# A change to a kernel

A Trainium2 kernel in raw Bass. Each change is traced through the code before it is run; then its result is given, and at the end why.

## The inputs

The reference program's inputs, by name, type and shape:

~~~text
L0_attn_x: float32 [4, 1024, 256]
L0_attn_Wq: float32 [256, 256]
L0_attn_bq: float32 [256]
L0_attn_Wk: float32 [256, 256]
L0_attn_bk: float32 [256]
L0_attn_Wv: float32 [256, 256]
L0_attn_bv: float32 [256]
L0_attn_Wo: float32 [256, 256]
L0_attn_bo: float32 [256]
L0_ffn_w_gate: float32 [8, 256]
L0_ffn_W1: float32 [8, 256, 1024]
L0_ffn_b1: float32 [8, 1024]
L0_ffn_W2: float32 [8, 1024, 256]
L0_ffn_b2: float32 [8, 256]
L1_attn_h_filter: float32 [4, 256]
L1_attn_g_filter: float32 [4, 256]
L1_attn_h_synth: float32 [4, 256]
L1_attn_g_synth: float32 [4, 256]
L1_attn_norm_gamma: float32 [256]
L1_attn_norm_beta: float32 [256]
L1_ffn_gate_w: float32 [8, 256]
L1_ffn_w1: float32 [8, 256, 256]
L1_ffn_b1: float32 [8, 256]
L1_ffn_w2: float32 [8, 256, 256]
L1_ffn_b2: float32 [8, 256]
~~~

## The kernel

This version passes the check below. Parts that the changes do not touch are left out, as marked.

~~~python
from collections import namedtuple
from contextlib import ExitStack
import concourse.bass as bass
from concourse import mybir
FP32 = mybir.dt.float32
BF16 = mybir.dt.bfloat16
I32 = mybir.dt.int32
ALU = mybir.AluOpType
ACT = mybir.ActivationFunctionType
AX = mybir.AxisListType
P = 128
B, S, D = 4, 1024, 256
# ... lines 13 to 16 left out
TB = S // P
# ... lines 18 to 236 left out
def stage_attention(nc, a, c):
    KT = TB
    with ExitStack() as stack:
# ... lines 240 to 294 left out
        with nc.Block() as block:
# ... lines 296 to 342 left out
            def _(pool):
# ... lines 344 to 371 left out
                for h in range(2 * B):
                    pool.wait_ge(c.x_loaded[h], 16)
                    nc.gpsimd.tensor_tensor(xin[h][:, :, :], xin[h][:, :, :],
                                            bcast(bo[:, :].unsqueeze(1), [P, TB // 2, D]), ALU.add).then_inc(c.bias_added, 1)
# ... lines 376 to 527 left out
def stage_output(nc, a, c, w2, w2_loaded):
    PAIRS, HB = TB // 2, TB // 2
    with ExitStack() as stack:
# ... lines 531 to 539 left out
        with nc.Block() as block:
# ... lines 541 to 553 left out
            def _(pe):
                keep_awake(nc, c, p_idle, 5)
                pe.wait_ge(c.wo_loaded, 16)
                for i in range(NT // 2):
                    b, s = i // PAIRS, i % PAIRS
# ... lines 559 to 569 left out
            def _(dve):
                for i in range(NT // 2):
                    b, s = i // PAIRS, i % PAIRS
# ... lines 573 to 609 left out
        link(v.scalar_tensor_tensor(out=tmp[:, :], in0=tmp[:, :], scalar=0.25, in1=tmp[:, :],
                                    op0=ALU.mult, op1=ALU.mult))
# ... lines 612 to 618 left out
        link(v.scalar_tensor_tensor(out=c.nmr[:, :], in0=c.mean[:, :], scalar=-1.0, in1=c.rstd[:, :],
                                    op0=ALU.mult, op1=ALU.mult))
# ... lines 621 to 623 left out
def normalised(nc, c, out, i):
    return nc.vector.tensor_scalar(out, c.y[:, bass.ds(i, 1), :].rearrange("p a d -> p (a d)"),
                                   c.rstd[:, bass.ds(i, 1)], c.nmr[:, bass.ds(i, 1)], ALU.mult, ALU.add)
def stage_gate(nc, c, wgate, rows):
    HB, HALVES, BUFS, TURNS = TB // 2, 2 * B, 8, 6
    GROUPS, COLS = 4, TB * P // 4
    with ExitStack() as stack:
        mem = Mem(nc, stack)
        wg = mem.sb("g_w", [P, KC, 32])
        st = [mem.sb(f"g_rows{u}", [P, HB, D]) for u in range(BUFS)]
        xt = [mem.sb(f"g_rows_t{u}", [P, KC, TB * P]) for u in range(2)]
# ... lines 635 to 644 left out
        OWN = HB - 1
# ... lines 646 to 648 left out
        with nc.Block() as block:
# ... lines 650 to 663 left out
            def _(dve):
                def norm(h):
                    wait_from(dve, turned, (h - BUFS) * 2 + 2)
                    wait_from(dve, stored[h % BUFS], h // BUFS * 16)
                    for t in range(OWN):
                        last = normalised(nc, c, st[h % BUFS][:, t, :], h * HB + t)
                    last.then_inc(ready, 1)
                def copy(b):
                    bank = 4 * b + 3
                    dve.wait_ge(turned, bank + 1)
                    nc.vector.tensor_copy(xt[b % 2][:, 1, HB * P:TB * P], p_tr[bank % TURNS][:, :]).then_inc(dve_copied, 1)
                def keep(b):
                    dve.wait_ge(logits_turned, b + 1)
                    nc.vector.tensor_copy(
                        c.logits[:, b * TB * E:(b + 1) * TB * E].rearrange("p (j s e) -> p j s e", j=GROUPS, s=2),
# ... lines 679 to 691 left out
            def _(pe):
                def turn(b):
                    for h in range(2):
                        pe.wait_ge(ready, 2 * b + h + 1)
                        for k in range(KC):
# ... lines 697 to 700 left out
                            for t in range(HB):
# ... lines 702 to 737 left out
            def _(act):
                def norm(h):
                    wait_from(act, turned, (h - BUFS) * 2 + 2)
                    wait_from(act, stored[h % BUFS], h // BUFS * 16)
                    for t in range(OWN, HB):
                        i = h * HB + t
# ... lines 744 to 746 left out
                def copy(b):
                    for i in range(3):
# ... lines 749 to 752 left out
                        nc.scalar.activation(xt[b % 2][:, i % 2, i // 2 * HB * P:(i // 2 + 1) * HB * P],
# ... lines 754 to 1148 left out
def experts_tiles(nc, c, mem, banks, tiles, F, w1, w2, b2, func, rows, sums, w2_loaded, b_loaded):
# ... lines 1150 to 1169 left out
    PAIRS = (tiles - 5) // 2
    def sequence(eng, tile):
        tile(0, 0, 0)
        tile(1, 1, 0)
        with eng.Fori(0, PAIRS) as g:
# ... lines 1175 to 1330 left out
def stage_channels(nc, c, src, w):
    HB, HALVES = TB // 2, B * 2
    with ExitStack() as stack:
# ... lines 1334 to 1339 left out
        PAIRS = [(0, 2), (1, 3), (4, 6), (5, 7)]
        with nc.Block() as block:
            @block.sync
            def _(sp):
                w.load_filters(sp)
                for h in range(HALVES):
                    sp.dma_start(c.y[:, h * HB:(h + 1) * HB, :], rows[:, h * HB:(h + 1) * HB, :])\
# ... lines 1347 to 1352 left out
            def _(dve):
# ... lines 1354 to 1356 left out
                for h in range(HALVES):
                    dve.wait_ge(loaded[h], 16)
                    for i in range(h * HB, (h + 1) * HB):
# ... lines 1360 to 1362 left out
                with dve.Fori(0, B) as b:
                    for t in range(TB):
                        normalised(nc, c, c.x2[:, bass.ds(b * TB + t, 1), :].rearrange("p a d -> p (a d)"),
                                   b * TB + t).then_inc(ready, 1)
            @block.tensor
            def _(pe):
                pe.wait_ge(loaded[HALVES - 2], 16)
                keep_awake(nc, c, p_tr[3], 14)
                for b in range(B):
                    for s, pair in enumerate(PAIRS):
                        pe.wait_ge(ready, b * TB + pair[1] + 1)
                        wait_from(pe, copied, (b - 1) * len(PAIRS) + s + 1)
                        for k in range(KC):
                            for j, t in enumerate(pair):
                                at = (k * 2 + j) * P
                                mm = nc.tensor.transpose(p_tr[s][:, at:at + P],
                                                         c.x2[:, b * TB + t, k * P:(k + 1) * P], c.ident[:, :])
                        mm.then_inc(turned, 1)
            @block.scalar
            def _(act):
# ... lines 1383 to 1385 left out
                with act.Fori(0, B) as b:
                    for s, pair in enumerate(PAIRS):
                        act.wait_ge(turned, b * len(PAIRS) + s + 1)
# ... lines 1389 to 1394 left out
def stage_wavelet(nc, a, c, w):
    with ExitStack() as stack:
# ... lines 1397 to 1414 left out
        order, sums_ready = mem.sem("w_order"), mem.sem("w_sums_ready")
# ... lines 1416 to 1427 left out
        var, root, tmp = [mem.sb("w_" + name, [P, TB]) for name in ("var", "root", "tmp")]
        var_ready, root_ready, scale_ready = mem.sem("w_var_ready"), mem.sem("w_root_ready"), mem.sem("w_scale_ready")
        norm_ready = mem.sem("w_norm_ready")
        shifted = [x[:, :, :, :].rearrange("p c b n -> p (c b n)")[:, 0:NT // 2 * D].rearrange("p (i d) -> p i d", d=D)
                   for x in (c.xe, c.xo)]
        HB = TB // 2
        PAIRS = TB // 2
# ... lines 1435 to 1443 left out
        with nc.Block() as block:
            @block.vector
            def _(dve):
# ... lines 1447 to 1487 left out
                heads = P // HD
                for n in range(B * KC):
                    b, k = n // KC, n % KC
                    last = v.tensor_scalar(zm[:, n, n * heads:(n + 1) * heads], blocks[:, 0:P:HD], z[:, k, b:b + 1], None,
                                           ALU.mult)
                last.then_inc(z_spread, 1)
                for b in range(B):
                    dve.wait_ge(turned, 2 * b + 1)
                    v.tensor_copy(qt[:, b, :, :, :].rearrange("p c j n -> p (c j n)"), banks[2 * b][:, :])\
                        .then_inc(qt_copied, 1)
                for b in range(B):
                    dve.wait_ge(kv_made, b + 1)
                    for k in range(KC):
                        last = v.tensor_tensor(kvm[:, b, k, :], banks[b][:, k * P:(k + 1) * P], blocks[:, :], ALU.mult)
                    last.then_inc(kv_ready, 1)
                dve.wait_ge(den_made, 1)
                link(v.tensor_scalar(den[:, :], banks[4][0:NH, 0:L2], 1e-6, None, ALU.add))
                v.reciprocal(den[:, :], den[:, :]).then_inc(inv_ready, 1)
                dve.wait_ge(syn2_begun, 2 * KC)
                even, odd = part(low1, 1, L2, 2), part(low1, 2, L2, 2)
                for n in range(2):
                    for dst, terms in ((even, EVEN), (odd, ODD)):
                        for k in range(KC):
                            if n + 1 < len(terms):
                                off, t = terms[n + 1]
                                last = add_tap(dst(k), part(high2, off, L2)(k), total(1, t)(k))
                    link(last)
                def attention(b):
                    dve.wait_ge(nd_made, b + 1)
                    dve.wait_ge(inv_copied, b + 1)
                    n = 2 * (b % 2) + 4
                    v.tensor_tensor(al[:, :, b, 1:1 + L2], banks[n][:, :].rearrange("p (c n) -> p c n", c=KC),
                                    inv[b % 2][:, :, :], ALU.mult).then_inc(nd_used, 1)
                    dve.wait_ge(nd_used, b + 1)
                    even, odd = of_batch(low1, b, 1, L2, 2), of_batch(low1, b, 2, L2, 2)
                    for n in range(3):
                        for dst, terms in ((odd, ODD), (even, EVEN)):
                            for k in range(KC):
                                if n < len(terms):
                                    off, t = terms[n]
                                    last = add_tap(dst(k), of_batch(al, b, off, L2)(k), total(0, t)(k))
                        if n < 2:
                            link(last)
                    last.then_inc(syn2_ready, 1)
                def tile(i):
                    dve.wait_ge(tile_made, i + 1)
                    v.tensor_tensor(c.y[:, 2 * i:2 * i + 2, :].rearrange("p a d -> p (a d)"), banks[i % 4][:, :],
                                    c.x2[:, 2 * i:2 * i + 2, :].rearrange("p a d -> p (a d)"), ALU.add)\
                        .then_inc(tile_used, 1)
                    dve.wait_ge(tile_used, i + 1)
                    for j in range(2):
                        last = row_stats(nc, c, 2 * i + j)
                    if i % PAIRS == PAIRS - 1:
                        link(last)
                def shift(b):
                    v.tensor_tensor(shifted[b // 2][:, b % 2 * TB:(b % 2 + 1) * TB, :], c.x2[:, b * TB:(b + 1) * TB, :],
                                    bcast(beta[:, :].unsqueeze(1), [P, TB, D]), ALU.add)
                def variances(b):
                    cut = slice(b * TB, (b + 1) * TB)
                    even, odd = c.six[:, cut, 1], c.six[:, cut, 4]
                    mean = c.mean[:, cut]
                    v.tensor_tensor(var[:, :], c.six[:, cut, 2], c.six[:, cut, 5], ALU.add)
                    v.tensor_tensor(mean, even, odd, ALU.add)
                    link(v.tensor_tensor(tmp[:, :], even, odd, ALU.subtract))
                    v.tensor_scalar(var[:, :], var[:, :], 1.0 / D, 1e-5, ALU.mult, ALU.add)
                    v.tensor_scalar(mean, mean, 0.5, None, ALU.mult)
                    link(v.scalar_tensor_tensor(out=tmp[:, :], in0=tmp[:, :], scalar=0.25, in1=tmp[:, :],
                                                op0=ALU.mult, op1=ALU.mult))
                    v.tensor_tensor(var[:, :], var[:, :], tmp[:, :], ALU.add).then_inc(var_ready, 1)
                def scales(b):
                    cut = slice(b * TB, (b + 1) * TB)
                    mean, rstd, nmr = c.mean[:, cut], c.rstd[:, cut], c.nmr[:, cut]
                    dve.wait_ge(root_ready, b + 1)
                    link(v.reciprocal(rstd, root[:, :]))
                    link(v.tensor_tensor(tmp[:, :], rstd, rstd, ALU.mult))
                    link(v.tensor_tensor(tmp[:, :], tmp[:, :], var[:, :], ALU.mult))
                    link(v.tensor_scalar(tmp[:, :], tmp[:, :], -0.5, 1.5, ALU.mult, ALU.add))
                    link(v.tensor_tensor(rstd, rstd, tmp[:, :], ALU.mult))
                    v.scalar_tensor_tensor(out=nmr, in0=mean, scalar=-1.0, in1=rstd, op0=ALU.mult, op1=ALU.mult)\
                        .then_inc(scale_ready, 1)
# ... lines 1568 to 1574 stand in the diff
                        last = row_stats(nc, c, i)
                    return last
                attention(0)
                attention(1)
                dve.wait_ge(affine_loaded, 32)
                dve.wait_ge(high_made, B * KC)
                shift(0)
                for b in range(B):
                    for i in range(b * PAIRS, (b + 1) * PAIRS):
# ... lines 1584 to 1597 stand in the diff
                roots.vector(dve, c, link)
            @block.scalar
            def _(act):
                def first_tap(dst, src, scalar, sem):
                    nc.scalar.activation(dst, src, ACT.Copy, scale=scalar).then_inc(sem, 1)
                def copy_high1(n):
                    act.wait_ge(high_made, n + 1)
                    b, k = n // KC, n % KC
                    nc.scalar.activation(high1[:, k, b, 1:1 + L1], banks[n % 4][:, :], ACT.Copy)\
                        .then_inc(high_copied, 1)
                def copy_high2(n):
                    act.wait_ge(high2_made, n + 1)
                    b, k = n // KC * 2, n % KC
                    nc.scalar.activation(high2[:, k, b:b + 2, 1:1 + L2],
                                         banks[4 + n][:, :].rearrange("p (b n) -> p b n", b=2), ACT.Copy)\
                        .then_inc(high2_copied, 1)
                def normalise(b):
# ... lines 1615 to 1621 stand in the diff
                            one.then_inc(norm_ready, 1)
                def copy_inv(b):
                    act.wait_ge(nd_made, b + 1)
                    wait_from(act, nd_used, b - 1)
                    nc.scalar.activation(inv[b % 2][:, :, :].rearrange("p c n -> p (c n)"), banks[2 * (b % 2) + 5][:, :],
                                         ACT.Copy).then_inc(inv_copied, 1)
                def begin_low2(k):
                    act.wait_ge(low1_ready, k + 1)
                    first_tap(low2[:, k, :, :], part(low1, 0, L2, 2)(k), tap(0, 0)(k), low2_begun)
                act.wait_ge(loaded, 16)
                first_tap(part(low1, 1, L1)(1), part(c.xo, 0, L1)(1), tap(0, 0)(1), low1_begun)
                copy_high1(0)
                copy_high1(1)
                begin_low2(0)
                copy_high1(2)
                copy_high1(3)
                begin_low2(1)
                copy_high2(0)
                copy_high2(1)
                act.wait_ge(min_ready, 1)
                qf = q[:, :, :, :].rearrange("p c b n -> p (c b n)")
                nc.scalar.activation(qf, qf, ACT.Exp).then_inc(exp_ready, 1)
                copy_high2(2)
                copy_high2(3)
                for b in range(B):
                    act.wait_ge(turned, 2 * b + 2)
                    nc.scalar.activation(htt[:, b, :, :, :].rearrange("p c j n -> p (c j n)"),
                                         banks[2 * b + 1][:, :], ACT.Copy).then_inc(ht_copied, 1)
                act.wait_ge(high2_copied, B // 2 * KC)
                act.wait_ge(sums_ready, 1)
                for k in range(KC):
                    first_tap(part(low1, 1, L2, 2)(k), part(high2, 0, L2)(k), total(1, 0)(k), syn2_begun)
                    first_tap(part(low1, 2, L2, 2)(k), part(high2, 1, L2)(k), total(1, 3)(k), syn2_begun)
                w.diagonals(act, 4, 5, lambda j: total(1, j))
                w.diagonals(act, 9, 5, lambda j: total(0, j))
                copy_high1(4)
                copy_high1(5)
                copy_inv(0)
                copy_inv(1)
                copy_high1(6)
                copy_high1(7)
                copy_inv(2)
                copy_inv(3)
                for b in range(B):
                    normalise(b)
                roots.scalar(act)
            @block.tensor
            def _(pe):
                def make_high1(n):
                    b, k = n // KC, n % KC
                    for j, (src, at) in enumerate(((c.xo, 0), (c.xe, 0), (c.xo, 1), (c.xe, 1))):
                        mm = nc.tensor.matmul(banks[n % 4][:, :], diag[:, k, j, :], src[:, k, b, at:at + L1],
                                              start=(j == 0), stop=(j == 3))
                    mm.then_inc(high_made, 1)
                def numerators(b):
                    pe.wait_ge(kv_ready, b + 1)
                    wait_from(pe, nd_used, b - 1)
                    for k in range(KC):
                        nc.tensor.matmul(banks[2 * (b % 2) + 5][:, k * L2:(k + 1) * L2],
                                         spread[:, (b * KC + k) * P:(b * KC + k + 1) * P], den[:, :], start=True, stop=True)
                    for k in range(KC):
                        mm = nc.tensor.matmul(banks[2 * (b % 2) + 4][:, k * L2:(k + 1) * L2], kvm[:, b, k, :],
                                              q[:, k, b, :], start=True, stop=True)
                    mm.then_inc(nd_made, 1)
                def denominators():
                    pe.wait_ge(z_spread, 1)
                    for n in range(B * KC):
                        mm = nc.tensor.matmul(banks[4][0:NH, 0:L2], zm[:, n, :], q[:, n % KC, n // KC, :],
                                              start=(n == 0), stop=(n == B * KC - 1))
                    mm.then_inc(den_made, 1)
                pe.wait_ge(diag_ready, 1)
                for n in range(4):
                    make_high1(n)
                for n in range(B // 2 * KC):
                    b, k = n // KC * 2, n % KC
                    pe.wait_ge(low1_ready, KC)
                    for j in range(4):
                        mm = nc.tensor.matmul(banks[4 + n][:, :], diag[:, k, j, :],
                                              low1[:, k, b:b + 2, j:j + 2 * L2 - 1:2], start=(j == 0), stop=(j == 3))
                    mm.then_inc(high2_made, 1)
# ... lines 1702 to 1733 left out
                for i in range(NT // 2):
                    b, at = i // PAIRS, i % PAIRS * P
# ... lines 1736 to 1750 left out
class Finish:
# ... lines 1752 to 1754 left out
    def __init__(self, nc, c, mem, src, out):
# ... lines 1756 to 1765 left out
        self.scale_ready = mem.sem("f_scale_ready")
# ... lines 1767 to 1784 left out
    def statistics(self, dve):
        nc, c = self.nc, self.c
        link = Chain(dve, self.order)
        for half in range(2):
# ... lines 1789 to 1810 left out
            nc.vector.scalar_tensor_tensor(out=nmr, in0=mean, scalar=-1.0, in1=rstd, op0=ALU.mult, op1=ALU.mult)\
                .then_inc(self.scale_ready, 1)
        dve.wait_ge(self.scale_ready, 2)
        for h in (4, 5):
            for i in range(h * self.EACH, (h + 1) * self.EACH):
                last = normalised(nc, c, self.rows[:, i, :], i)
            last.then_inc(self.dve_rows, 1)
    def roots_and_rows(self, act):
# ... lines 1819 to 1829 left out
        act.wait_ge(self.scale_ready, 1)
# ... lines 1831 to 1834 left out
        act.wait_ge(self.scale_ready, 2)
# ... lines 1836 to 1839 left out
def build(nc, a, out):
# ... lines 1841 to 1852 left out
    with ExitStack() as stack:
# ... lines 1854 to 1858 left out
        c.nmr = mem.sb("nmr", [P, NT])
# ... lines 1860 to 1864 left out
        with ExitStack() as inner:
# ... lines 1866 to 1871 left out
            c.v = flat[:, 0:half].rearrange("p (n t r) -> p n t r", n=NH, t=TB)
            c.probs = flat[:, half:2 * half].rearrange("p (t s) -> p t s", t=TB)
            c.y = flat[:, half:2 * half].rearrange("p (i d) -> p i d", d=D)
            c.o_t = late[:, 0:BLOCKS * S].rearrange("p (n s) -> p n s", n=BLOCKS)
            with ExitStack() as outer:
# ... lines 1877 to 1890 left out
                with ExitStack() as heads:
# ... lines 1892 to 1898 left out
                    c.xin = [hm.sb(f"c_x{u}", [P, TB // 2, D]) for u in range(2 * B)]
# ... lines 1900 to 1991 left out
~~~

## The check

Each version is built for the chip and then run in the instruction-level simulator with its race detector on. The run must end, and the outputs must be finite and agree with the reference within bounds. A version can fail by a data race, a semaphore race, a deadlock, NaN or inf, wrong values, a read of memory that it has not written, or a refusal by the build. The simulator fills memory that was never written with NaN and refuses most reads of bytes that still belong to an earlier tile.

## Change 1, to the kernel above

~~~diff
--- before.py
+++ after.py
@@ -1568,7 +1568,8 @@
                 def affine(b, h):
                     at, of_half = b * TB + h * HB, (b % 2 * 2 + h) * HB
                     y = c.y[:, at:at + HB, :]
-                    dve.wait_ge(norm_ready, 2 * b + h + 1)
+                    if (b, h) != (B - 1, 0):
+                        dve.wait_ge(norm_ready, 2 * b + h + (b < B - 1))
                     link(v.tensor_tensor(y, y, bcast(gamma[:, :].unsqueeze(1), [P, HB, D]), ALU.mult))
                     link(v.tensor_tensor(y, y, shifted[b // 2][:, of_half:of_half + HB, :], ALU.add))
                     for i in range(at, at + HB):
@@ -1584,14 +1585,16 @@
                         tile(i)
                         if i < B - 1:
                             shift(i + 1)
+                        if b > 0 and i % PAIRS in (1, 2):
+                            affine(b - 1, i % PAIRS - 1)
                     variances(b)
-                    if b > 0:
-                        affine(b - 1, 0)
                     scales(b)
                     if b + 2 < B:
                         attention(b + 2)
-                    if b > 0:
-                        affine(b - 1, 1)
+                dve.wait_ge(scale_ready, B)
+                for j in range((B - 1) * TB, (B - 1) * TB + HB):
+                    last = normalised(nc, c, c.y[:, j, :], j)
+                link(last)
                 for h in range(2):
                     last = affine(B - 1, h)
                 link(last)
@@ -1615,7 +1618,7 @@
                     act.wait_ge(var_ready, b + 1)
                     nc.scalar.activation(root[:, :], var[:, :], ACT.Sqrt).then_inc(root_ready, 1)
                     act.wait_ge(scale_ready, b + 1)
-                    for i in range(b * TB, (b + 1) * TB):
+                    for i in range(b * TB + (HB if b == B - 1 else 0), (b + 1) * TB):
                         one = nc.scalar.activation(c.y[:, i, :], c.y[:, i, :], ACT.Identity,
                                                    scale=c.rstd[:, i:i + 1], bias=c.nmr[:, i:i + 1])
                         if i % HB == HB - 1:
~~~

### Trace

1. The diff, hunk by hunk.
- `affine`: the wait on `norm_ready` is skipped for (3, 0). Elsewhere its value is `2*b + h + (b < B - 1)`. `c.y`, `shifted` and `gamma` accesses are untouched.
- DVE main loop: `affine(b-1, 0)` leaves the gap between `variances(b)` and `scales(b)`, and `affine(b-1, 1)` leaves the end of the trip. Both now run after tiles with `i % PAIRS` 1 and 2. After the loop come a wait on `scale_ready` >= 4, four `normalised` calls on rows 24..27 of `c.y`, and a `link`.
- ACT `normalise`: for b = 3 the loop starts at row 28 instead of 24.

2. Semaphore totals for `norm_ready`. TB = 8, HB = 4, B = 4. ACT increments when `i % HB == HB - 1`.
- b = 0: rows 3 and 7 give 1 and 2.
- b = 1: rows 11 and 15 give 3 and 4.
- b = 2: rows 19 and 23 give 5 and 6.
- b = 3: rows 28..31 give one increment at row 31, so 7.

Waits: affine(0,0) 1, (0,1) 2, (1,0) 3, (1,1) 4, (2,0) 5, (2,1) 6, (3,1) 6+1+0 = 7. The last wait equals the last value that can be reached. The bool adds as an integer. All printed increments come from ACT, whose queue is strict FIFO, so no rival increment can meet a wait early.

3. Placement. PAIRS = 4.
- b = 0: i = 0..3, no affine.
- b = 1: tile(4); tile(5), affine(0,0); tile(6), affine(0,1); tile(7).
- b = 2: affine(1,0) after tile(9), affine(1,1) after tile(10).
- b = 3: affine(2,0) after tile(13), affine(2,1) after tile(14).
- The tail runs affine(3,0) and affine(3,1).

Each of the eight halves runs once.

4. Can the earlier wait deadlock? At tile(5), DVE waits for `norm_ready` >= 1. ACT reaches it through `copy_inv(2)`, `copy_inv(3)`, `var_ready` >= 1, the Sqrt and `scale_ready` >= 1. `copy_inv(3)` needs `nd_made` 4, whose PE position is in left-out lines. The question closes without them: DVE has already passed `dve.wait_ge(root_ready, b + 1)` in scales(0), and `root_ready` is raised by the Sqrt after both copies in ACT program order. From there ACT needs only `scale_ready` >= 1, which scales(0) raises before any tile of b = 1. For b = 2, normalise(1) similarly needs only var_ready 2 and scale_ready 2, both issued in trip 1. For b = 3 it is trip 2's values.

5. Does PE wait on something now delayed behind an affine? PE's tile banks are released by `tile_used`, which `tile(i)` raises before the affine is issued. ACT in normalise(b-1) waits on nothing from PE. The affine therefore delays later tiles but closes no cycle.

6. Does affine(b-1) touch data of the tile in progress? At b = 1, tile(5) writes `c.y` rows 10, 11 and its row_stats cover those. affine(0,0) uses rows 0..3. At b = 3, tile(14) has rows 28, 29 and affine(2,1) rows 20..23. The batches are disjoint. ACT's writes to rows 0..3 precede `norm_ready` 1, and rows 4..7 precede 2, matching the two halves.

7. `c.six`: affine overwrites statistics of batch b-1. Their first reader, variances(b-1), ended with links and a `var_ready` that ACT had to meet before `norm_ready`, so the reads are over. variances(b) reads only batch b, whose last row_stats is linked at `i % PAIRS == PAIRS - 1`; no affine follows that tile inside the loop. The body of `row_stats` is left out, but its instructions now sit among the same kind of calls.

8. `shifted`: shift(1), shift(2), shift(3) follow tiles 0, 1, 2, all in b = 0. The first affine comes after tile(5). Between them stand the waits of `tile_used`, the link at tile(3) and those of variances(0). For a same-engine read-after-write the Trainium skill's Vector page says that the DRAIN is no fence and a semaphore is needed; these waits supply it. `affine_loaded` 32 comes before shift(0), so gamma is present too.

9. The removed block between `variances(b)` and `scales(b)`: did it carry a needed wait? scales(b) first waits `root_ready` >= b+1. ACT raises that only after `var_ready` b+1, which is attached to variances' final op reading `tmp` and writing `var`. So `tmp`, `var` and `mean` are complete before scales reads or rewrites them. The single `root` buffer is rewritten for b+1 only after var_ready b+2, later than the linked `reciprocal(rstd, root)`.

At the trip's end, affine(b-1,1) no longer separates scales from the next tiles. The next variances rewrites `tmp` and `var` after the tile waits and links; their previous readers in scales were linked. `attention` uses `al`, `low1` and `inv`, none of them named by affine.

10. The new tail. scales(3) writes `rstd` through `link(...)`, and `nmr` carries `scale_ready` number 4. `dve.wait_ge(scale_ready, B)` waits for exactly that. All scale_ready increments are DVE's own, four in total, so the wait is reachable and unambiguous.

The j loop covers 24..27. `normalised` reads `c.y[:, bass.ds(j, 1), :]` as [P, 256] and writes `c.y[:, j, :]`, the same shape. Are those operands legal? The tensor and both [P, 1] scalars are SBUF; rstd and nmr are used as a pair by this helper elsewhere. In place, source and destination coincide exactly, so the partial-overlap hazard of a two-port mode does not arise: each port writes only the positions it has read.

11. Who else touches rows 24..27? They were made by tile(12) and tile(13); both writes were waited for by `tile_used`, and the row_stats reads are behind the link at tile(15). ACT's b = 3 range is now 28..31, so no row is normalised twice and none is missed. ACT and DVE both read rstd and nmr at the same time, which is harmless.

12. affine(3,0) has no norm_ready wait. Is its read of rows 24..27 ordered? `link(last)` follows the fourth normalised; with DVE in order, the three before it are done too. The next multiply then reads finished bytes. affine(3,1) waits for 7, after ACT's row 31. The final `link(last)` still covers the last row_stats before `roots.vector`.

13. Values: DVE computes y*rstd + nmr and ACT computes the same scale-and-bias through Identity. Only rounding can differ. No buffer is added, so space is unchanged.

14. Weighing. The riskiest new access is the in-place DVE normalisation of rows 24..27 beside ACT's normalise(3). It is closed by `dve.wait_ge(scale_ready, B)`, by the ACT range starting at 28, and by the `link(last)` before affine(3,0). The changed count reaches exactly 7. What remains is a possible use of `norm_ready` in left-out lines, with no printed evidence for one. The forecast is a pass.

Verdict before the run: it passes the check (chance of passing: 94 in 100).

### Result

The version passed the check. It also gave the right result on a Trainium2 chip.

## Why change 1 passed

A near version failed with a data race:

~~~text
RaceCondition: Single-core race (core 0)
READ(nmr) without proper synchronization with prior op WRITE(nmr) which is DVE instruction #2083, but this READ is only synchronized with DVE instructions through #2082.
Prior Instruction I-8080 : DVE TensorScalarPtr wait:S[w_order]>=67 out=[dt.float32@nmr_set+24:[[32, 128], [1, 8]]] in=[dt.float32@mean_set+24:[[32, 128], [1, 8]], -1, dt.float32@rstd_set+24:[[32, 128], [1, 8]]] op0=AluOpType.mult reverse0=False op1=AluOpType.mult reverse1=False apply_transpose=False is_tensor_scalar_addr=False is_scalar_tensor_tensor=True is_tensor_tensor_scan=False negate_second_output=False  update:S[w_scale_ready]++1
[cut]
~~~

From that version to this one:

~~~diff
--- before.py
+++ after.py
@@ -1592,4 +1592,5 @@
                     if b + 2 < B:
                         attention(b + 2)
+                dve.wait_ge(scale_ready, B)
                 for j in range((B - 1) * TB, (B - 1) * TB + HB):
                     last = normalised(nc, c, c.y[:, j, :], j)
~~~

The delicate place is the new tail. DVE now normalises rows 24 to 27 of `c.y` itself, taking `c.rstd` and `c.nmr` as [P, 1] scalars. In `scales(3)` each write of `rstd` is closed by `link(...)`, but the `nmr` write, the last instruction, carries only `.then_inc(scale_ready, 1)`. Nothing else in DVE's printed code waits for it: at b = 3, `b + 2 < B` is false, so no `attention` follows. `dve.wait_ge(scale_ready, B)` is the wait for that fourth and last increment.

The near version lacks exactly that line. Its message names I-8080, the write of `nmr_set+24` with `w_scale_ready`++1, as DVE #2083, while the read is synchronised with DVE only through #2082. The reader is cut off; it is likely the first `normalised` call, for row 24. The rule is in the message and in the Trainium skill's Vector page: the DRAIN between two DVE instructions does not order a read after a write, and a [P, 1] statistic used as the next scalar can be read stale. That page measured this on trn2; the near version's chip run is not run.

The rest holds because ACT's b = 3 loop starts at row 28, `norm_ready` ends at 7, which `affine(3, 1)` awaits, and `link(last)` covers the four new writes before `affine(3, 0)`.

The trace in hindsight. The forecast was right. Step 10 decided it: `scale_ready` reaches four, all from DVE, and the wait asks for four; step 14 named that line first of the three things that close the risk. Recounted: `norm_ready` gives 1 to 6 for b = 0 to 2 and 7 at row 31; the affines run after tiles 5, 6, 9, 10, 13 and 14; `tile(12)` and `tile(13)` write rows 24 to 27. The simulator pass settles, for the simulator, the open doubts of steps 7 and 14 about the unseen body of `row_stats` and a possible further use of `norm_ready`. Step 4 did not need the left-out PE lines.

To carry over. When work moves from ACT to the DVE that computed its per-partition scalars, check that a wait or an explicit drain on DVE itself covers the completion of the last scalar write (the wait may be on that write's increment or on one that ACT makes after waiting for it, as with `root_ready` in `scales`), since the semaphore increment that served ACT by itself orders nothing on DVE.
